# A change to a kernel

A Trainium2 kernel in raw Bass. Each change is traced through the code before it is run; then its result is given, and at the end why.

## The inputs

From the reference program:

~~~python
kernel_name = 'mk_xattn_ffn_d2_seqx_r8_d050d2'
~~~

The reference program's inputs, by name, type and shape:

~~~text
x: float32 [16, 128, 128]
ctx_1024: float32 [16, 128, 128]
fside_BxSx4_0: float32 [16, 128, 4]
L0_xattn_Wq: float32 [1024, 128]
L0_xattn_bq: float32 [1024]
L0_xattn_Wk: float32 [1024, 128]
L0_xattn_bk: float32 [1024]
L0_xattn_Wv: float32 [1024, 128]
L0_xattn_bv: float32 [1024]
L0_xattn_Wo: float32 [128, 1024]
L0_xattn_bo: float32 [128]
L0_xattn_Wg: float32 [16, 8]
L0_xattn_bg: float32 [16]
L0_ffn_w1: float32 [512, 128]
L0_ffn_b1: float32 [512]
L0_ffn_w2: float32 [128, 512]
L0_ffn_b2: float32 [128]
L1_xattn_igate_kernel: float32 [384, 8]
L1_xattn_igate_bias: float32 [8]
L1_xattn_fgate_kernel: float32 [384, 8]
L1_xattn_fgate_bias: float32 [8]
L1_ffn_router_w: float32 [128, 16]
L1_ffn_gate_w: float32 [16, 128, 64]
L1_ffn_up_w: float32 [16, 128, 64]
L1_ffn_down_w: float32 [16, 64, 128]
L1_ffn_shared_gate_w: float32 [128, 128]
L1_ffn_shared_up_w: float32 [128, 128]
L1_ffn_shared_down_w: float32 [128, 128]
~~~

## The kernel

This version passes the check below. Parts that the changes do not touch are left out, as marked.

~~~python
from contextlib import ExitStack
import math
import concourse.bass as bass
from concourse import mybir
F32 = mybir.dt.float32
BF16 = mybir.dt.bfloat16
F16 = mybir.dt.float16
ALU = mybir.AluOpType
ACT = mybir.ActivationFunctionType
AX = mybir.AxisListType
P = 128
B = 16
# ... lines 13 to 16 left out
HG = 4
# ... lines 18 to 28 left out
E1 = 16
FX = 64
EC = E1 * FX // P
# ... lines 32 to 42 left out
NSPLIT = 3
def after(eng, sem, value):
    if isinstance(value, int) and value <= 0:
        return
    eng.wait_ge(sem, value)
# ... lines 48 to 53 left out
    def add(self, ins):
        self.n += 1
        ins.then_inc(self.sem, 1)
    def sync(self):
        self.eng.wait_ge(self.sem, self.n)
    def then(self, ins):
        self.add(ins)
        self.sync()
# ... lines 62 to 72 left out
def build(nc, T, out, stage):
    ctx = ExitStack()
    with ctx:
        def sb(name, shape, dt=F32, where=ctx):
            return where.enter_context(nc.sbuf_tensor(name, shape, dt))
# ... lines 78 to 81 left out
        identb = sb("identb", [P, P], BF16)
# ... lines 83 to 85 left out
        steps = dict(dve=Order(ctx.enter_context(nc.semaphore("dve_order"))),
                     pool=Order(ctx.enter_context(nc.semaphore("pool_order"))),
                     asked=ctx.enter_context(nc.semaphore("sqrt_asked")),
                     shift=sb("ln_shift", [P, B]),
                     shift_ready=ctx.enter_context(nc.semaphore("ln_shift_ready")),
                     dve_xn=ctx.enter_context(nc.semaphore("dve_xn")),
                     act_xn=ctx.enter_context(nc.semaphore("act_xn")),
                     given=ctx.enter_context(nc.semaphore("sqrt_given")),
                     spent=[])
        later = dict(
# ... lines 96 to 104 left out
            rw=sb("rw", [P, E1]),
            moe_w2=sb("moe_w2", [P, 3, 2, NC, P], F16),
            rw2=sb("rw2", [P, 2, E1], F16),
            rowmax=sb("rowmax", [P, B, 1]),
            gk=sb("gk", [P, 3, 2, H1]),
            gb=sb("gb", [P, 2, H1]),
            gate_in=ctx.enter_context(nc.semaphore("gate_in")),
            ffn_in=ctx.enter_context(nc.semaphore("ffn_in")),
            moe_in=ctx.enter_context(nc.semaphore("moe_in")),
# ... lines 114 to 119 stand in the diff
        with for_attention:
            attention_phases(nc, T, sb, for_attention, x_sb, ctx_sb, ctxT2, ident, identb, bnst, mv, rstd,
                             later, steps)
        for name, shape, dt in (("order_i", [P, E1], mybir.dt.int32), ("desc", [P, E1], F32),
                                ("coefT", [P, B, P], BF16), ("spread", [P, EC, 2, FX], BF16)):
            later[name] = sb(name, shape, dt)
        with ExitStack() as for_mlstm:
            ahead = dict(
# ... lines 128 to 131 left out
                kS_in=for_mlstm.enter_context(nc.semaphore("ml_kS_in")),
                rows_set=for_mlstm.enter_context(nc.semaphore("ml_rows_set")),
            )
            if stage >= 2:
                with ExitStack() as scope:
                    ffn_phase(nc, T, sb, scope, x_sb, ctx_sb, ctxT2, ident, identb, bnst, mv, rstd, steps, later,
                              ahead)
            if stage >= 3:
                with ExitStack() as scope:
                    mlstm_phase(nc, T, sb, scope, x_sb, ctx_sb, ctxT2, ident, identb, bnst, mv, rstd, steps, later,
                                ahead)
        if stage >= 4:
            with ExitStack() as scope:
                moe_phase(nc, sb, scope, x_sb, ident, identb, bnst, mv, rstd, steps, later, out)
        else:
            s_out = ctx.enter_context(nc.semaphore("s_out"))
# ... lines 148 to 152 left out
def attention_phases(nc, T, sb, scope, x_sb, ctx_sb, ctxT2, ident, identb, bnst, mv, rstd, later, steps):
# ... lines 154 to 173 left out
    with ExitStack() as prep:
        prepare_phase(nc, T, sb, prep, x_sb, ctx_sb, ctxT2, ident, identb, bnst, mv, rstd, steps, **buf)
    with ExitStack() as loop:
        attention_loop(nc, T, sb, loop, x_sb, ctxT2, identb, ident, bnst, mv, later, steps, **buf)
def prepare_phase(nc, T, sb, scope, x_sb, ctx_sb, ctxT2, ident, identb, bnst, mv, rstd, steps,
# ... lines 179 to 255 left out
    def flat(a):
        return a.rearrange("p g m -> p (g m)")
# ... lines 258 to 263 left out
    def columns_of_places():
        return place[:, :, 0:2].unsqueeze(3).to_broadcast([P, B, 2, GN])
    def spun_bank(c):
        return psB[:, c % 4].rearrange("p (j h) m -> p j (h m)", j=2)
    with nc.Block() as block:
# ... lines 269 to 277 left out
        def _(act):
# ... lines 279 to 283 left out
            nc.scalar.copy(half_of_kinds(0), columns_of_places()).then_inc(kinds_ready, 1)
            def beta_out(t):
                act.wait_ge(beta_psum, t + 1)
                nc.scalar.copy(beta[:, 4 * t:4 * t + 4], psB[:, t]).then_inc(beta_ready, 1)
# ... lines 288 to 306 left out
            def spun_high(c):
# ... lines 308 to 310 left out
                nc.scalar.copy(spun_hi[:, c % 4], psB[:, c % 4].rearrange("p a m -> p (a m)")
# ... lines 312 to 337 left out
            nc.scalar.copy(spin_hi[:], angle[:]).then_inc(spin_hi_ready, 1)
            nc.scalar.preload_act_table(ACT.Exp)
            act.wait_ge(wave_ready, 1)
            nc.scalar.copy(emb2[:, 0, 0], wave[:, 0]).then_inc(emb_hi, 1)
# ... lines 342 to 348 left out
        def _(pool):
# ... lines 350 to 352 left out
            order.add(g.memset(identb[:], 0.0))
# ... lines 354 to 356 left out
            g.affine_select(out=identb[:], in_=identb[:], compare_op=ALU.not_equal, fill=1.0,
# ... lines 358 to 363 left out
            pool.dma_start(bo_in[:], T["L0_xattn_bo"].rearrange("(o n) -> o n", o=1)
                           .to_broadcast([P, P])).then_inc(bias_in, 16)
# ... lines 366 to 371 left out
            order.then(g.tensor_tensor(kron[:], wgp[:].unsqueeze(2).to_broadcast([P, H0, GN]),
                                       delta32[:].unsqueeze(1).to_broadcast([P, H0, GN]), ALU.mult))
            order.then(g.tensor_copy(kron2[:, 0], kron[:]))
            order.add(g.tensor_tensor(kron2[:, 1], kron[:], kron2[:, 0], ALU.subtract))
            pool.wait_ge(lnshift_ready, 1)
            for t in range(4):
                b = 4 * t + 2
                g.tensor_scalar(xn[:, b], x_sb[:, b], mv[:, b, 0:1], rstd[:, b:b + 1],
                                ALU.subtract, ALU.mult).then_inc(xn_pool, 1)
            pool.wait_ge(mix2_ready, 1)
            g.tensor_tensor(mixer[:], mix2[:].unsqueeze(2).to_broadcast([P, H0, HALF, TERMS]),
                            batch8[:].unsqueeze(1).unsqueeze(3).to_broadcast([P, H0, HALF, TERMS]),
                            ALU.mult).then_inc(mixer_ready, 1)
            pool.wait_ge(emb_hi, 1)
            order.add(g.tensor_tensor(emb2[:, 0, 1], wave[:, 0], emb2[:, 0, 0], ALU.subtract))
            pool.wait_ge(spin2_ready, 1)
            order.add(g.tensor_tensor(spin[:].rearrange("p (j q) m -> p j q m", j=2),
                                      spin2[:].rearrange("p (j m) -> p j m", j=2).unsqueeze(2)
                                      .to_broadcast([P, 2, HALF, P]),
                                      batch8[:].unsqueeze(1).unsqueeze(3).to_broadcast([P, 2, HALF, P]), ALU.mult))
        @block.vector
        def _(dve):
# ... lines 394 to 399 left out
            v.tensor_copy(repeat[:].rearrange("p g (k n) -> p g k n", n=GN),
                          ident[:].rearrange("p (g n) -> p g n", n=GN).unsqueeze(2)
                          .to_broadcast([P, NG, NG, GN])).then_inc(repeat_ready, 1)
            dve.wait_ge(box_in, 16)
            order.add(v.tensor_tensor(place[:, :, 0:2], box[:, :, 0:2], box[:, :, 2:4], ALU.add))
            order.add(v.tensor_tensor(place[:, :, 2:4], box[:, :, 2:4], box[:, :, 0:2], ALU.subtract))
# ... lines 406 to 414 left out
            for part in range(NSPLIT):
                order.add(v.tensor_copy(sizes[:, :, 4 * part:4 * part + 4].rearrange("p b (t d) -> p b t d", d=2),
                                        area[:].unsqueeze(3).to_broadcast([P, B, 2, 2])))
            order.sync()
            v.engine_nop().then_inc(sizes_ready, 1)
            order.add(v.tensor_reduce(wave4[:], term[:, 0:12].rearrange("p (a f) -> p f a", a=NSPLIT),
# ... lines 421 to 428 left out
            for a, kind in enumerate((6, 2)):
                order.add(v.tensor_copy(wide[:, a, 0:12].rearrange("h (n t d) -> h n t d", n=NSPLIT, d=2),
                                        wgh[:, kind:kind + 2].unsqueeze(1).unsqueeze(3)
                                        .to_broadcast([H0, NSPLIT, 2, 2])))
            order.add(v.tensor_copy(wide[:, 0, 12:14], wgh[:, 8:9].to_broadcast([H0, 2])))
            for k in range(2):
                order.add(v.tensor_copy(wgk[:, 2 * k:2 * k + 2], wgh[:, 4 * k:4 * k + 2].unsqueeze(2)
                                        .to_broadcast([H0, 2, GN])))
            order.sync()
            v.tensor_copy(wider[:], wide[:].unsqueeze(2).to_broadcast([H0, 2, HALF, TERMS])
# ... lines 439 to 441 left out
            order.then(v.tensor_tensor(picked[:], picks, kind2[:].unsqueeze(1).to_broadcast([P, NG * B * 2, 2]),
# ... lines 443 to 452 left out
            for b in range(2):
                for g in range(NG):
                    order.add(v.tensor_scalar(arg[:, b, g], beta[:, b], alpha[:, b, g:g + 1], gamma[:, b, g:g + 1],
                                              ALU.subtract, ALU.mult))
# ... lines 457 to 483 left out
            def low_half(n):
                dve.wait_ge(hi_ready, n + 1)
                hi, lo, up = halves(n)
                v.scalar_tensor_tensor(out=lo, in0=psT[:, n % 3], scalar=up, in1=hi, op0=ALU.mult,
                                       op1=ALU.subtract).then_inc(lo_ready, 1)
# ... lines 489 to 496 left out
            v.scalar_tensor_tensor(out=flat(mix2[:]), in0=flat(mix_hi[:]), scalar=less_mix[:, 0:1],
                                   in1=flat(mix[:, 0]), op0=ALU.mult, op1=ALU.add).then_inc(mix2_ready, 1)
# ... lines 499 to 506 left out
            v.scalar_tensor_tensor(out=rounds[:], in0=rounds[:], scalar=ROUND, in1=turned[:], op0=ALU.subtract,
                                   op1=ALU.subtract).then_inc(rounds_ready, 1)
# ... lines 509 to 513 left out
            v.scalar_tensor_tensor(out=flat(whole[:].rearrange("p b g m -> p (b g) m")),
                                   in0=flat(whole[:].rearrange("p b g m -> p (b g) m")), scalar=ROUND,
                                   in1=flat(turns[:].rearrange("p b g m -> p (b g) m")), op0=ALU.subtract,
                                   op1=ALU.subtract).then_inc(frac_ready, 1)
            for t in range(4):
                for b in range(4 * t, 4 * t + XN_DVE):
                    v.tensor_scalar(xn[:, b], x_sb[:, b], mv[:, b, 0:1], rstd[:, b:b + 1],
                                    ALU.subtract, ALU.mult).then_inc(xn_dve, 1)
# ... lines 522 to 626 left out
def attention_loop(nc, T, sb, scope, x_sb, ctxT2, identb, ident, bnst, mv, later, steps,
                   xT2, wT2, woT, kron2, spin, spun, biasT, bo_row, beta, alpha, gamma, least2,
                   arg, turns, whole, wave, emb2, vx2):
    def sem(name):
        return scope.enter_context(nc.semaphore(name))
# ... lines 632 to 634 left out
    prob = sb("prob", [P, 2, HG, P], F32, scope)
# ... lines 636 to 640 left out
    def bank(name):
        return scope.enter_context(nc.psum_tensor(name, [P, HG, P], F32))
# ... lines 643 to 669 left out
    def flat(a):
        return a.rearrange("p g m -> p (g m)")
    def pair_flat(a):
        return a.rearrange("p b g m -> p (b g m)")
    with nc.Block() as block:
# ... lines 675 to 691 left out
        def _(pool):
            nc.clear_and_free_semaphores(steps["spent"])
            def gated():
                pool.sem_inc(pool_gate, 1)
            def low_emb(g, par):
                pool.wait_ge(emb_hi, g)
                gated()
                nc.gpsimd.tensor_tensor(emb2[:, par, 1], wave[:, par], emb2[:, par, 0],
                                        ALU.subtract).then_inc(emb_lo_odd if par else emb_lo_even, 2)
            def low_gprob(b, u):
                pool.wait_ge(gphi_ready, UN * b + u + 1)
                gated()
                nc.gpsimd.tensor_tensor(gprob2[:, u % 2, 1], gprob[:, u % 2], gprob2[:, u % 2, 0],
                                        ALU.subtract).then_inc(gplo_ready, 1)
            def add_bias(t):
                rows = x_sb[:, 4 * t:4 * t + 4]
# ... lines 708 to 720 left out
        def _(pe):
            mm_ = nc.tensor.matmul
# ... lines 723 to 873 left out
        def _(act):
# ... lines 875 to 886 left out
            def attT_out(b, half, frm):
                act.wait_ge(attT_psum, 2 * b + half + 1)
                after(act, op_psum, b)
                nc.scalar.copy(attT[:, 4 * half:4 * half + 4], aux[frm][:]).then_inc(attT_ready, 1)
            def gprob_hi(b, u):
                act.wait_ge(gprob_ready, UN * b + u + 1)
                after(act, pv_psum, UN * b + u - 1)
                nc.scalar.copy(gprob2[:, u % 2, 0], gprob[:, u % 2]).then_inc(gphi_ready, 1)
# ... lines 895 to 908 left out
            def high_emb(g, par):
                after(act, wave_ready, g - 1)
                after(act, geo_psum, UN * (g - 1))
                nc.scalar.copy(emb2[:, par, 0], wave[:, par]).then_inc(emb_hi, 1)
# ... lines 913 to 962 left out
        def _(dve):
# ... lines 964 to 988 left out
            def v_lo(b, par, half):
                dve.wait_ge(vhi_ready, 2 * b + half + 1)
                v.tensor_tensor(vx2[:, par, 1, 8 * half:8 * half + 8, 0:DK],
                                aux[half][:].rearrange("p a m -> p (a m)").rearrange("p (h e) -> p h e", e=DK),
                                vx2[:, par, 0, 8 * half:8 * half + 8, 0:DK], ALU.subtract).then_inc(v_ready, 1)
# ... lines 994 to 1016 left out
            def fraction(g, par):
                dve.wait_ge(whole_ready, g - 1)
                dve.wait_ge(turns_ready, g - 1)
                v.scalar_tensor_tensor(out=flat(whole[:, par]), in0=flat(whole[:, par]), scalar=ROUND,
                                       in1=flat(turns[:, par]), op0=ALU.subtract,
                                       op1=ALU.subtract).then_inc(frac_ready, 1)
# ... lines 1023 to 1108 left out
def layernorm_all(v, steps, count, order, dve, first, bnst, mv, rstd, eps=LN_EPS):
# ... lines 1110 to 1117 left out
def dve_normalises(v, steps, t, xn, x_sb, mv, rstd):
    for b in range(4 * t, 4 * t + 4 - ACT_XN):
        v.tensor_scalar(xn[:, b], x_sb[:, b], mv[:, b, 0:1], rstd[:, b:b + 1],
                        ALU.subtract, ALU.mult).then_inc(steps["dve_xn"], 1)
# ... lines 1122 to 1131 left out
def stack_part(eng, dest, halves, place, part, sem, chunks=range(GH1)):
    for c in chunks:
        for a in range(2):
            row = HW1 * (2 * c + a)
            at = 64 * a + HW1 * place
            eng.dma_start(dest[at:at + HW1, c], halves[row:row + HW1, part]).then_inc(sem, 16)
def ffn_phase(nc, T, sb, scope, x_sb, ctx_sb, ctxT2, ident, identb, bnst, mv, rstd, steps, later, ahead):
    TG = 4
    NT = B // TG
    BY_ACT = (2, 2, 2, FC)
    def sem(name):
        return scope.enter_context(nc.semaphore(name))
# ... lines 1144 to 1163 left out
    psY = [scope.enter_context(nc.psum_tensor(f"psFY{i}", [P, TG * P], F32)) for i in range(2)]
# ... lines 1165 to 1174 left out
    with nc.Block() as block:
        @block.sync
        def _(sp):
            gk, gb, w_in = later["gk"], later["gb"], later["gate_in"]
            for k, name in enumerate(("L1_xattn_igate", "L1_xattn_fgate")):
                with nc.allow_non_contiguous_dma(reason="small gate weights, once"):
                    sp.dma_start(gk[:, :, k], T[name + "_kernel"].rearrange("(s p) h -> p s h", p=P)).then_inc(w_in, 16)
                sp.dma_start(gb[:, k], T[name + "_bias"].rearrange("(o h) -> o h", o=1)
                             .to_broadcast([P, H1])).then_inc(w_in, 16)
# ... lines 1184 to 1192 left out
        def _(act):
# ... lines 1194 to 1196 left out
            nc.scalar.copy(q1T[:], psW[:, :, 0:P]).then_inc(qT_ready, 1)
            act_normalises(nc, act, steps, 1, xn, x_sb, rstd)
            act.wait_ge(qT_psum, 2)
            nc.scalar.copy(q2T[:], psW[:, :, 0:P]).then_inc(qT_ready, 1)
# ... lines 1201 to 1220 left out
            for t in range(NT):
# ... lines 1222 to 1224 left out
                nc.scalar.activation(xf[:, t % 2], psY[t % 2][:], ACT.Identity, bias=sc2[:, 1:2],
# ... lines 1226 to 1229 left out
            nc.scalar.copy(ahead["v2"][:, 0, :, :, 0:HW1], ctx_sb[:].rearrange("p b (h e) -> p b h e", h=H1))
        @block.vector
        def _(dve):
# ... lines 1233 to 1244 left out
            order.then(v.tensor_tensor(rowmax, rowmax, mv[:, :, 0], ALU.subtract))
# ... lines 1246 to 1251 left out
            def quant_bias(bias, sc, rc):
# ... lines 1253 to 1255 left out
                order.then(v.tensor_scalar(bias, bias, ROUND, None, ALU.subtract))
                order.then(v.tensor_tensor(bias, bias, sc, ALU.mult))
            for t in range(NT):
                dve.wait_ge(xf_ready, t + 1)
                order.then(v.tensor_scalar(xf[:, t % 2], xf[:, t % 2], 255.0, ROUND, ALU.min, ALU.add))
                v.tensor_scalar(xq[:, TG * t:TG * t + TG].rearrange("p b d -> p (b d)"), xf[:, t % 2], ROUND,
                                None, ALU.subtract).then_inc(xq_ready, 1)
# ... lines 1263 to 1275 left out
            def whole(t):
                order.sync()
                dve.wait_ge(hr_ready, sum(BY_ACT[:t + 1]))
                v.tensor_scalar(hq[:, t], hid[:, t], ROUND, 255.0, ALU.subtract, ALU.min).then_inc(hq_ready, 1)
# ... lines 1280 to 1304 left out
        def _(pe):
            mm_ = nc.tensor.matmul
            def widest(k):
                pe.wait_ge(top_ready, k + 1)
                mm_(psR[:], top[:, k:k + 1].to_broadcast([P, P]), ident[:], start=True,
                    stop=True).then_inc(top_psum, 1)
            for k, q in enumerate((q1, q2)):
# ... lines 1312 to 1314 left out
                for c in range(FC):
                    mm = nc.tensor.transpose(psW[:, c, 0:P], q[:, c], identb[:])
# ... lines 1317 to 1327 left out
            for t in range(NT):
                pe.wait_ge(xq_ready, t + 1)
                for c in range(FC):
# ... lines 1331 to 1333 left out
                    mm_(psH[n % 2][:], q1T[:, c], xq[:, TG * t:TG * t + TG], start=True,
                        stop=True).then_inc(h_psum, 1)
            widest(1)
            def second(t):
# ... lines 1338 to 1340 left out
                for c in range(FC):
                    mm = mm_(psY[t % 2][:], q2T[:, c], hq[:, t, c], start=(c == 0), stop=(c == FC - 1))
# ... lines 1343 to 1355 left out
def mlstm_phase(nc, T, sb, scope, x_sb, ctx_sb, ctxT2, ident, identb, bnst, mv, rstd, steps, later, ahead):
# ... lines 1357 to 1362 left out
    def sem(name):
        return scope.enter_context(nc.semaphore(name))
# ... lines 1365 to 1378 left out
    peak3 = sb("peak3", [P, NSPLIT, P], BF16, scope)
    gain3 = sb("gain3", [P, NSPLIT, P], BF16, scope)
# ... lines 1381 to 1399 left out
    with ExitStack() as prep, nc.Block() as block:
# ... lines 1401 to 1412 left out
        def _(sp):
# ... lines 1414 to 1416 left out
            sp.wait_ge(parts_ready, NSPLIT)
            sp.wait_ge(ahead["rows_set"], 2)
            for part in range(NSPLIT):
                sp.dma_start(rows_of(rowX, part), peak3[:, part]).then_inc(peak_in, 16)
        @block.gpsimd
        def _(pool):
# ... lines 1423 to 1434 left out
            order.then(g.tensor_tensor(gain_left[:], gain[:], gain3[:, 0], ALU.subtract))
            order.then(g.tensor_copy(gain3[:, 1], gain_left[:]))
            order.then(g.tensor_tensor(gain_left[:], gain_left[:], gain3[:, 1], ALU.subtract))
            g.tensor_copy(gain3[:, 2], gain_left[:]).then_inc(gain_parts, 1)
        @block.scalar
        def _(act):
# ... lines 1441 to 1444 left out
            for t in range(4):
                act.wait_ge(qT_psum, t + 1)
                nc.scalar.copy(qT2[:, 0, 4 * t:4 * t + 4], psT[t % 2][:]).then_inc(qhi_ready, 1)
# ... lines 1448 to 1459 left out
            for part in range(NSPLIT):
                act.dma_start(rows_of(rowW, NSPLIT + part), gain3[:, part]).then_inc(gain_in, 16)
        @block.vector
        def _(dve):
# ... lines 1464 to 1468 left out
            v.scalar_tensor_tensor(out=gk2[:, 1], in0=flat_gk, scalar=W_UP, in1=gk2[:, 0], op0=ALU.mult,
                                   op1=ALU.subtract).then_inc(gk_ready, 1)
# ... lines 1471 to 1477 left out
            for t in range(4):
                dve.wait_ge(qhi_ready, t + 1)
                v.tensor_tensor(qT2[:, 1, 4 * t:4 * t + 4], psT[t % 2][:], qT2[:, 0, 4 * t:4 * t + 4],
                                ALU.subtract).then_inc(qlo_ready, 1)
            dve.wait_ge(gate_psum, 1)
            for k in range(2):
                for odd in range(2):
                    v.scalar_tensor_tensor(out=gates[:, k, odd].rearrange("p r j c -> p c (r j)"),
                                           in0=psI[:, HALF * odd:HALF * odd + HALF, k].rearrange("p c r j -> p c (r j)"),
                                           scalar=1.0 / W_UP, in1=gb_turned[:, k].unsqueeze(1).to_broadcast([P, HALF, H1]),
# ... lines 1488 to 1493 left out
            order.then(v.tensor_tensor(low[:], low[:], soft[:], ALU.subtract))
            order.then(v.tensor_tensor_scan(csum[:], ones[:], low[:], 0.0, ALU.mult, ALU.add))
            v.tensor_tensor(gain[:], psF[:, 0], csum[:], ALU.subtract).then_inc(gain_ready, 1)
# ... lines 1497 to 1500 left out
            for part in range(NSPLIT):
                v.tensor_copy(peak3[:, part], peak[:]).then_inc(parts_ready, 1)
                dve.wait_ge(parts_ready, part + 1)
                if part < NSPLIT - 1:
                    order.then(v.tensor_tensor(peak[:], peak[:], peak3[:, part], ALU.subtract))
        @block.tensor
        def _(pe):
            mm_ = nc.tensor.matmul
            def gate_products(b, s, src):
                for x_part, w_part in PARTS:
                    mm = mm_(psI[:, place(b)], src[:, x_part, b],
# ... lines 1512 to 1536 left out
    with ExitStack() as loop, nc.Block() as block:
# ... lines 1538 to 1545 left out
        def flat(a):
            return a.rearrange("p j n -> p (j n)")
        @block.gpsimd
        def _(pool):
            order = steps["pool"].on(pool)
            made_at = (2, 4, 6, 8, 10)
            order.add(nc.gpsimd.tensor_tensor(v2[:, 1, :, :, 0:HW1], ctx_sb[:].rearrange("p b (h e) -> p b h e", h=H1),
                                              v2[:, 0, :, :, 0:HW1], ALU.subtract))
            def routing_constants(b):
                spread, order_i = later["spread"], later["order_i"]
                if b == made_at[0]:
# ... lines 1557 to 1564 stand in the diff
                    order.then(nc.gpsimd.affine_select(out=spread[:], in_=spread[:], compare_op=ALU.not_equal,
# ... lines 1566 to 1572 stand in the diff
                    nc.gpsimd.tensor_tensor(cmat2[:, b % 3, 1, g], cmat[:, b % 2, g], cmat2[:, b % 3, 0, g],
                                            ALU.subtract).then_inc(clo_ready, 1)
                routing_constants(b)
            for t in range(4):
                bs = slice(4 * t, 4 * t + 4)
                pool.wait_ge(y_ready, t + 1)
                nc.gpsimd.tensor_tensor(x_sb[:, bs], x_sb[:, bs], xn[:, bs], ALU.add).then_inc(x_ready, 1)
        @block.tensor
        def _(pe):
            mm_ = nc.tensor.matmul
            def exponents(b):
                for g in range(G):
                    n = G * b + g
                    after(pe, d_ready, n - RING + 1)
                    mm_(psA[n % RING][:], identb[:], future[:].unsqueeze(1).to_broadcast([P, GH, P]), start=True,
                        stop=False, skip_group_check=True)
                if b == 0:
                    pe.wait_ge(peak_in, 16 * NSPLIT)
                    pe.wait_ge(gain_in, 16 * NSPLIT)
                for j in range(GH):
                    for g in range(G):
                        at = 32 * (2 * (b % 2) + g)
                        mm = mm_(psA[(G * b + g) % RING][:, j], rowW[at:at + 2 * NSPLIT, j, b // 2],
                                 rowX[at:at + 2 * NSPLIT, j, b // 2], start=False, stop=(j == GH - 1),
# ... lines 1597 to 1599 left out
            def scores(b):
                after(pe, c_ready, G * b + 1 - RING + 1)
                for j in range(GH):
                    for g in range(G):
                        at = 64 * g
                        mm = mm_(psS[(G * b + g) % RING][:, j], kS[at:at + STACK, j, b], qS[at:at + STACK, j, b],
# ... lines 1606 to 1608 left out
            def values(b):
                pe.wait_ge(clo_ready, G * b + G)
                after(pe, n_ready, b - 1)
                for h in range(H1):
                    for c_part, v_part in PARTS:
                        mm = mm_(psN[b % 2][:, h], cmat2[:, b % 3, c_part, h % 2, h // 2], v2[:, v_part, b, h],
# ... lines 1615 to 1628 left out
        def _(act):
            def decays(b):
                for g in range(G):
                    n = G * b + g
                    act.wait_ge(a_psum, n + 1)
                    after(act, c_ready, n - G + 1)
                    nc.scalar.activation(decay[:, g], psA[n % RING][:], ACT.Exp).then_inc(d_ready, 1)
            def high(b, g):
                act.wait_ge(c_ready, G * b + g + 1)
                after(act, n_psum, b - 2)
                nc.scalar.copy(cmat2[:, b % 3, 0, g], cmat[:, b % 2, g]).then_inc(chi_ready, 1)
            def sums(b):
                act.wait_ge(n_psum, b + 1)
                nc.scalar.copy(num[:, b], psN[b % 2][:]).then_inc(n_ready, 1)
# ... lines 1643 to 1653 left out
        def _(dve):
            v = nc.vector
            def weigh(b, g):
# ... lines 1657 to 1659 left out
                after(dve, clo_ready, n - 2 * G + 1)
                v.scalar_tensor_tensor(out=flat(cmat[:, b % 2, g]), in0=flat(psS[n % RING][:]), scalar=HW1 ** -0.5,
                                       in1=flat(decay[:, g]), op0=ALU.mult, op1=ALU.mult).then_inc(c_ready, 1)
            def squares(b):
                par = b % 2
                dve.wait_ge(n_ready, b + 1)
                after(dve, ms_ready, b - 1)
# ... lines 1667 to 1671 left out
            def low_weights(n):
                raw, hi, lo = expert_halves(later)[n]
                dve.wait_ge(later["moe_hi"], n + 1)
                v.scalar_tensor_tensor(out=lo, in0=raw, scalar=W_UP, in1=hi, op0=ALU.mult,
                                       op1=ALU.subtract).then_inc(later["moe_lo"], 1)
# ... lines 1677 to 1710 left out
            for t in range(4):
                bs = slice(4 * t, 4 * t + 4)
                v.tensor_tensor(xn[:, bs].rearrange("p b (h e) -> p b h e", h=H1), num[:, bs, :, 0:HW1],
                                factor[:, bs].unsqueeze(3).to_broadcast([P, 4, H1, HW1]),
# ... lines 1715 to 1720 left out
def moe_phase(nc, sb, scope, x_sb, ident, identb, bnst, mv, rstd, steps, later, out):
    TG = 4
    NT = B // TG
    K3 = NSPLIT * E1
    RING = 4
    BANKS = 2
# ... lines 1727 to 1729 left out
    def sem(name):
        return scope.enter_context(nc.semaphore(name))
    w2 = later["moe_w2"]
    rw2 = later["rw2"]
    desc, coefT, spread, const_ready = (later[k] for k in ("desc", "coefT", "spread", "moe_const"))
    xn = sb("xn4", [P, B, P], F32, scope)
    xT2 = sb("xTe2", [P, 2, B, P], F16, scope)
    prob = sb("prob4", [P, B, E1], F32, scope)
    best = sb("best", [P, B], F32, scope)
# ... lines 1739 to 1745 stand in the diff
    inter2 = sb("inter2", [P, RING, 2, TG * P], F16, scope)
    sh_g = sb("sh_g", [P, NT, TG * P], F32, scope)
    sh_u = sb("sh_u", [P, NT, TG * P], F32, scope)
    sh_inter = sb("sh_inter", [P, NT, TG * P], F32, scope)
    sh_inter2 = sb("sh_inter2", [P, NT, 2, TG * P], F16, scope)
    psG = [scope.enter_context(nc.psum_tensor(f"psEG{i}", [P, TG * P], F32)) for i in range(BANKS)]
    psU = [scope.enter_context(nc.psum_tensor(f"psEU{i}", [P, TG * P], F32)) for i in range(BANKS)]
    psC = [scope.enter_context(nc.psum_tensor(f"psEC{i}", [P, TG * P], F32)) for i in range(BANKS)]
    psY = [scope.enter_context(nc.psum_tensor(f"psEY{i}", [P, TG, P], F32)) for i in range(2)]
    psR = psC[0][:, 0:B * E1].rearrange("p (b e) -> p b e", b=B)
# ... lines 1756 to 1758 left out
    coef_ready, coef_psum, coefT_ready = sem("moe_coef_ready"), sem("moe_coef_psum"), sem("moe_coefT_ready")
    sh_read, sh_made, sh_hi, sh_lo = (sem(n) for n in ("moe_sh_read", "moe_sh_made", "moe_sh_hi", "moe_sh_lo"))
    gu_psum, g_ready, prod_ready, c_psum, inter_ready, hi_ready, lo_ready, down_done, y_ready, stored = (
        sem(n) for n in ("moe_gu_psum", "moe_g_ready", "moe_prod_ready", "moe_c_psum", "moe_inter_ready",
                         "moe_hi_ready", "moe_lo_ready", "moe_down_done", "moe_y_ready", "moe_stored"))
# ... lines 1764 to 1770 stand in the diff
    def flat(a):
        return a.rearrange("p b d -> p (b d)")
    with nc.Block() as block:
        @block.sync
        def _(sp):
# ... lines 1776 to 1781 left out
        def _(pool):
# ... lines 1783 to 1785 left out
            def shared_low(t):
                pool.wait_ge(sh_hi, t + 1)
                nc.gpsimd.tensor_tensor(sh_inter2[:, t, 1], sh_inter[:, t], sh_inter2[:, t, 0],
                                        ALU.subtract).then_inc(sh_lo, 1)
            def low(n):
                ring = n % RING
                pool.wait_ge(hi_ready, n + 1)
                nc.gpsimd.tensor_tensor(inter2[:, ring, 1], inter[:, ring], inter2[:, ring, 0],
                                        ALU.subtract).then_inc(lo_ready, 1)
# ... lines 1795 to 1806 left out
        def _(act):
# ... lines 1808 to 1811 left out
            for t in range(NT):
                act.wait_ge(xT_psum, t + 1)
                nc.scalar.copy(xT2[:, 0, TG * t:TG * t + TG], turned(t)).then_inc(xhi_ready, 1)
            act.wait_ge(shifted, 1)
            nc.scalar.activation(prob[:], rest[:], ACT.Exp, scale=1.0 / W_UP).then_inc(exp_ready, 1)
            nc.scalar.preload_act_table(ACT.Silu)
            def shared(t):
                act.wait_ge(gu_psum, t + 1)
                nc.scalar.activation(sh_g[:, t], psG[t % BANKS][:], ACT.Silu, scale=1.0 / W_UP)
                nc.scalar.copy(sh_u[:, t], psU[t % BANKS][:]).then_inc(sh_read, 1)
            def shared_high(t):
                act.wait_ge(sh_made, t + 1)
# ... lines 1824 to 1830 stand in the diff
                nc.scalar.activation(act_g[:, n % RING], psG[n % BANKS][:], ACT.Silu,
                                     scale=1.0 / W_UP).then_inc(g_ready, 1)
            def high(n):
                act.wait_ge(inter_ready, n + 1)
                if n >= RING:
                    act.wait_ge(down_done, downs(n - RING))
                nc.scalar.copy(inter2[:, n % RING, 0], inter[:, n % RING]).then_inc(hi_ready, 1)
            for t in range(NT):
                shared(t)
            for n in range(BANKS):
# ... lines 1841 to 1846 left out
            for n in range(EC * NT):
                t, e = divmod(n, EC)
                if n >= BANKS:
                    gate(n)
                if n:
                    high(n - 1)
                if t < NT - 1 and e == SHARED_AT + 2:
                    shared_high(t + 1)
            high(EC * NT - 1)
        @block.vector
# ... lines 1857 to 1862 stand in the diff
            for t in range(NT):
                dve.wait_ge(xhi_ready, t + 1)
                v.tensor_tensor(xT2[:, 1, TG * t:TG * t + TG], turned(t), xT2[:, 0, TG * t:TG * t + TG],
                                ALU.subtract).then_inc(xlo_ready, 1)
            wide = [P, B, E1]
            def over(col):
                return col[:].unsqueeze(2).to_broadcast(wide)
            dve.wait_ge(r_psum, 1)
# ... lines 1871 to 1877 stand in the diff
                                                      in0=pick[:, 0].rearrange("p b e -> p (b e)"), scalar=-1e30,
                                                      in1=rest[:].rearrange("p b e -> p (b e)"),
                                                      op0=ALU.mult, op1=ALU.add))
                    order.then(v.tensor_reduce(best[:], key[:], AX.X, ALU.max))
                    order.then(v.tensor_tensor(key[:], key[:], over(best), ALU.is_equal))
                else:
                    order.then(v.tensor_scalar(key[:], rest[:], 0.0, None, ALU.is_equal))
                order.then(v.tensor_tensor(key[:], key[:], desc[:].unsqueeze(1).to_broadcast(wide), ALU.mult))
                order.then(v.tensor_reduce(best[:], key[:], AX.X, ALU.max))
                order.then(v.tensor_tensor(pick[:, k], key[:], over(best), ALU.is_equal))
            dve.wait_ge(exp_ready, 1)
            order.add(v.tensor_reduce(best[:], prob[:], AX.X, ALU.add))
            order.then(v.tensor_tensor(pick[:, 0], pick[:, 0], pick[:, 1], ALU.add))
            order.add(v.tensor_tensor(prob[:], prob[:], pick[:, 0], ALU.mult))
            order.then(v.reciprocal(best[:], best[:]))
            order.then(v.tensor_tensor(prob[:], prob[:], over(best), ALU.mult))
            for part in range(NSPLIT):
                order.then(v.tensor_copy(coef3[:, :, part], prob[:]))
                if part < NSPLIT - 1:
                    order.then(v.tensor_tensor(prob[:], prob[:], coef3[:, :, part], ALU.subtract))
            v.engine_nop().then_inc(coef_ready, 1)
            def residual(t):
                dve.wait_ge(down_done, (EC + 1) * (t + 1))
                xs = flat(x_sb[:, TG * t:TG * t + TG])
                v.scalar_tensor_tensor(out=xs, in0=flat(psY[t % 2][:]), scalar=W_UP ** -2, in1=xs,
                                       op0=ALU.mult, op1=ALU.add).then_inc(y_ready, 1)
            for n in range(EC * NT):
                t, e = divmod(n, EC)
                dve.wait_ge(g_ready, n + 1)
                v.tensor_tensor(prod[:, n % RING], act_g[:, n % RING], psU[n % BANKS][:],
# ... lines 1908 to 1911 left out
                dve.wait_ge(c_psum, n + 1)
                after(dve, lo_ready, n - RING + 1)
                v.tensor_tensor(inter[:, n % RING], prod[:, n % RING], psC[n % BANKS][:],
                                ALU.mult).then_inc(inter_ready, 1)
            dve.wait_ge(lo_ready, EC * NT - 2)
            for n in (EC * NT - 2, EC * NT - 1):
                dve.wait_ge(hi_ready, n + 1)
                v.tensor_tensor(inter2[:, n % RING, 1], inter[:, n % RING], inter2[:, n % RING, 0],
                                ALU.subtract).then_inc(lo_ready, 1)
            residual(NT - 1)
        @block.tensor
        def _(pe):
            mm_ = nc.tensor.matmul
# ... lines 1925 to 1932 left out
            for b in range(B):
                for x_part, w_part in PARTS:
                    mm = mm_(psR[:, b], xT2[:, x_part, b], rw2[:, w_part], start=(b == 0 and x_part + w_part == 0),
                             stop=(b == B - 1 and x_part == 1), skip_group_check=True)
            mm.then_inc(r_psum, 1)
            def products(e, t, bank):
                for kind, banks in ((0, psG), (1, psU)):
                    for w_part, x_part in PARTS:
                        mm = mm_(banks[bank][:], w2[:, kind, w_part, e], xT2[:, x_part, TG * t:TG * t + TG],
                                 start=(w_part + x_part == 0), stop=(w_part == 1))
                mm.then_inc(gu_psum, 1)
            def down(t, e, halves, begin, end):
                for j in range(TG):
                    for i_part, w_part in PARTS:
                        mm = mm_(psY[t % 2][:, j], halves[:, i_part, j * P:(j + 1) * P], w2[:, 2, w_part, e],
# ... lines 1948 to 1950 left out
            def shared(t):
                after(pe, sh_read, t - BANKS + 1)
                products(NC - 1, t, t % BANKS)
            def shared_down(t):
                pe.wait_ge(sh_lo, t + 1)
                if t == 0:
                    pe.wait_ge(coefT_ready, NT)
                if t < NT - 1:
                    after(pe, y_ready, t - 1)
                down(t, NC - 1, sh_inter2[:, t], t < NT - 1, False)
            def routed(n):
                if n < BANKS:
                    pe.wait_ge(sh_read, NT + n - BANKS + 1)
                else:
                    pe.wait_ge(prod_ready, n - BANKS + 1)
                products(n % EC, n // EC, n % BANKS)
            def coefficients(n):
# ... lines 1968 to 1976 stand in the diff
                    after(pe, y_ready, t - 1)
                pe.wait_ge(lo_ready, n + 1)
                down(t, e, inter2[:, n % RING], t == NT - 1 and e == 0, e == EC - 1)
# ... lines 1980 to 1986 stand in the diff
            for n in range(BANKS):
                routed(n)
# ... lines 1989 to 2008 stand in the diff
                routed_down(n)
_INS = ['x', 'ctx_1024', 'fside_BxSx4_0', 'L0_xattn_Wq', 'L0_xattn_bq', 'L0_xattn_Wk', 'L0_xattn_bk',
        'L0_xattn_Wv', 'L0_xattn_bv', 'L0_xattn_Wo', 'L0_xattn_bo', 'L0_xattn_Wg', 'L0_xattn_bg',
        'L0_ffn_w1', 'L0_ffn_b1', 'L0_ffn_w2', 'L0_ffn_b2', 'L1_xattn_igate_kernel', 'L1_xattn_igate_bias',
        'L1_xattn_fgate_kernel', 'L1_xattn_fgate_bias', 'L1_ffn_router_w', 'L1_ffn_gate_w', 'L1_ffn_up_w',
# ... lines 2014 to 2031 left out
~~~

## The check

Each version is built for the chip and then run in the instruction-level simulator with its race detector on. The run must end, and the outputs must be finite and agree with the reference within bounds. A version can fail by a data race, a semaphore race, a deadlock, NaN or inf, wrong values, a read of memory that it has not written, or a refusal by the build. The simulator fills memory that was never written with NaN and refuses most reads of bytes that still belong to an earlier tile.

## Change 1, to the kernel above

~~~diff
--- before.py
+++ after.py
@@ -114,6 +114,7 @@
             moe_hi=ctx.enter_context(nc.semaphore("moe_hi")),
             moe_lo=ctx.enter_context(nc.semaphore("moe_lo")),
             moe_const=ctx.enter_context(nc.semaphore("moe_const")),
+            spread_in=ctx.enter_context(nc.semaphore("moe_spread_in")),
             q_ready=ctx.enter_context(nc.semaphore("ffn_q_ready")),
         )
         for_attention = ExitStack()
@@ -1557,8 +1558,6 @@
                     order.add(nc.gpsimd.iota(order_i[:], pattern=[[-1, E1]], base=E1, channel_multiplier=0))
                     order.add(nc.gpsimd.memset(spread[:], 0.0))
                 if b == made_at[1]:
-                    order.add(nc.gpsimd.memset(later["coefT"][:], 0.0))
-                    order.sync()
                     nc.gpsimd.tensor_copy(later["desc"][:], order_i[:]).then_inc(later["moe_const"], 1)
                 if b in made_at[2:]:
                     part = made_at.index(b) - 2
@@ -1566,7 +1565,9 @@
                                                        fill=1.0, base=-E1 * part,
                                                        pattern=[[-2, EC], [-1, 2], [0, FX]], channel_multiplier=1))
                 if b == made_at[-1]:
-                    pool.sem_inc(later["moe_const"], 1)
+                    order.sync()
+                    pool.dma_start(spread[P // 2:P // 2 + NSPLIT * E1], spread[0:NSPLIT * E1]
+                                   ).then_inc(later["spread_in"], 16)
             for b in range(B):
                 for g in range(G):
                     pool.wait_ge(chi_ready, G * b + g + 1)
@@ -1739,7 +1740,7 @@
     key = sb("key", [P, B, E1], F32, scope)
     pick = sb("pick", [P, 2, B, E1], F32, scope)
     rest = sb("rest", [P, B, E1], F32, scope)
-    coef3 = sb("coef3", [P, B, NSPLIT, E1], BF16, scope)
+    coef3 = sb("coef3", [P, B, NSPLIT + 1, E1], BF16, scope)
     act_g = sb("act_g", [P, RING, TG * P], F32, scope)
     prod = sb("prod", [P, RING, TG * P], F32, scope)
     inter = sb("inter", [P, RING, TG * P], F32, scope)
@@ -1764,7 +1765,7 @@
     def turned(t):
         return psG[t % 2][:].rearrange("p (b d) -> p b d", b=TG)
     def coef_bank(t):
-        return flat(psY[1 - t % 2][:]).bitcast(BF16)[0:K3, TG * P * (t // 2):TG * P * (t // 2) + TG * P]
+        return flat(psY[1 - t % 2][:]).bitcast(BF16)[:, TG * P * (t // 2):TG * P * (t // 2) + TG * P]
     def downs(n):
         t, e = divmod(n, EC)
         return (EC + 1) * t + e + (2 if t < NT - 1 or e >= EC - 2 else 1)
@@ -1824,7 +1825,7 @@
                 nc.scalar.copy(sh_inter2[:, t, 0], sh_inter[:, t]).then_inc(sh_hi, 1)
             def coefT_out(t):
                 act.wait_ge(coef_psum, t + 1)
-                nc.scalar.copy(flat(coefT[0:K3, TG * t:TG * t + TG]), coef_bank(t)).then_inc(coefT_ready, 1)
+                nc.scalar.copy(flat(coefT[:, TG * t:TG * t + TG]), coef_bank(t)).then_inc(coefT_ready, 1)
             def gate(n):
                 act.wait_ge(gu_psum, NT + n + 1)
                 after(act, prod_ready, n - RING + 1)
@@ -1857,6 +1858,7 @@
         def _(dve):
             v = nc.vector
             order = steps["dve"].on(dve)
+            order.add(v.memset(coef3[:, :, NSPLIT], 0.0))
             layernorm_all(v, steps, 5, order, dve, B - TG, bnst, mv, rstd)
             for t in range(NT):
                 dve_normalises(v, steps, t, xn, x_sb, mv, rstd)
@@ -1871,7 +1873,7 @@
             order.then(v.tensor_reduce(best[:], psR, AX.X, ALU.max))
             order.then(v.tensor_tensor(rest[:], psR, over(best), ALU.subtract))
             dve.sem_inc(shifted, 1)
-            dve.wait_ge(const_ready, 2)
+            dve.wait_ge(const_ready, 1)
             for k in range(2):
                 if k:
                     order.then(v.scalar_tensor_tensor(out=key[:].rearrange("p b e -> p (b e)"),
@@ -1968,9 +1970,11 @@
                 t, e = divmod(n, EC)
                 if e == 0:
                     pe.wait_ge(coefT_ready, t + 1)
-                after(pe, inter_ready, n - BANKS + 1)
-                mm_(psC[n % BANKS][:], spread[:, e].rearrange("k a f -> k (a f)"), coefT[:, TG * t:TG * t + TG],
-                    start=True, stop=True).then_inc(c_psum, 1)
+                after(pe, inter_ready, n)
+                for z in range(BANKS):
+                    rows = slice(z * P // 2, z * P // 2 + K3)
+                    mm_(psC[(n + z) % BANKS][:], spread[rows, e + z].rearrange("k a f -> k (a f)"),
+                        coefT[rows, TG * t:TG * t + TG], start=True, stop=True).then_inc(c_psum, 1)
             def routed_down(n):
                 t, e = divmod(n, EC)
                 if e == 0:
@@ -1980,7 +1984,8 @@
             def turn_coefficients(t):
                 for j in range(TG):
                     mm = nc.tensor.transpose(coef_bank(t)[:, P * j:P * j + P],
-                                             coef3[:, TG * t + j].rearrange("p k e -> p (k e)"), identb[:])
+                                             coef3[:, TG * t + j].rearrange("p k e -> p (k e)").unsqueeze(1)
+                                             .to_broadcast([P, 2, P // 2]), identb[:])
                 mm.then_inc(coef_psum, 1)
             for t in range(NT):
                 shared(t)
@@ -1989,20 +1994,21 @@
             pe.wait_ge(coef_ready, 1)
             turn_coefficients(0)
             turn_coefficients(1)
-            pe.wait_ge(const_ready, 2)
-            for n in range(BANKS):
-                coefficients(n)
+            pe.wait_ge(const_ready, 1)
+            pe.wait_ge(later["spread_in"], 16)
+            coefficients(0)
             for t in (2, 3):
                 pe.wait_ge(coefT_ready, t - 1)
                 turn_coefficients(t)
             for n in range(EC * NT):
                 if n >= BANKS:
                     routed(n)
-                    coefficients(n)
                 if n >= LAG:
                     if (n - LAG) % EC == 0 and n - LAG < EC * (NT - 1):
                         shared_down((n - LAG) // EC)
                     routed_down(n - LAG)
+                if n >= BANKS and n % BANKS == 0:
+                    coefficients(n)
             for n in range(EC * NT - LAG, EC * NT):
                 if n == EC * NT - 2:
                     shared_down(NT - 1)
~~~

### Trace

1. The hunks in order.
 - A new semaphore `spread_in`.
 - Pool, `routing_constants`: at `made_at[1]` the memset of `coefT` and an `order.sync()` go. At `made_at[-1]` the `sem_inc` becomes `order.sync()` plus a DMA of `spread` rows 0:48 to rows 64:112.
 - `coef3` grows to [P, 16, 4, 16] BF16.
 - `coef_bank` covers all 128 partitions.
 - The ACT copy writes all rows of `coefT`.
 - DVE memsets `coef3[:, :, 3]`.
 - DVE waits for `const_ready` 1 instead of 2.
 - `coefficients(n)` issues two matmuls on row tiles 0 and 64 into psC[0] and psC[1].
 - `turn_coefficients` transposes a doubled [P, 2, 64] view.
 - PE waits for `const_ready` 1 and `spread_in` 16. One coefficients call serves two values of n and comes after the downs.

2. Constants. E1 = 16, FX = 64, EC = 16*64/128 = 8, K3 = 48. From `at = 32 * (2 * (b % 2) + g)`, G is 2.

3. Contents of `spread`. Parts 0, 1 and 2 run at b = 6, 8, 10, and fill 1 where p = 16*part + 2e + a, so rows 0 to 47 hold the pattern. The DMA copies them to 64:112. The last affine_select is an `order.then`, so the source is complete before the DMA is issued. PE waits for the full 16, and the Trainium skill's DMA page says only the full count means that the data has landed. The DMA and its readers are closed.

4. Contents of `coefT`. A transpose of 2*64 columns gives rows 0:48 as the parts, 48:64 as zeros, 64:112 as the parts again and 112:128 as zeros. The zeros come from the DVE memset, counted in `order` and so covered by each later `order.then` before `coef_ready`. All 128 rows are written by `coefT_out`, so the removed memset is not missed here. The bf16 output has 128 unit-step columns, an even run.

5. Row tiles. For n = 0, z = 0 uses rows 0:48 with `spread[.., 0]` into psC[0], and z = 1 uses rows 64:112 with `spread[.., 1]` into psC[1]. The last call, n = 30, has e = 6 and e+z = 7, within 8. n is always even, so each row tile has its own bank, and two row tiles never meet in one bank. psC[0] also holds `psR`; DVE's reads of it precede `coef_ready`, which PE waits for. Values agree with the old 128-row contraction, whose extra rows were zero.

6. Can the new PE order deadlock? `coefficients(n)` waits `inter_ready` >= n.
 - n = 0 needs no `inter_ready` wait and yields c_psum 1 and 2.
 - n = 2 needs inter 0 and 1, whose products and c_psum are there.
 - n = 3 needs prod_ready 2, and DVE gets that after inter 0.
 - n = 16 needs inter 15, with c_psum 16 issued at n = 14. ACT's gate(15) follows high(13), which needs down 9; PE has issued downs up to 16 - LAG, enough for LAG <= 7. The old order gave the same bound.
 - n = 30 is alike, and `routed(31)` needs only prod 29.
 LAG's line is left out, and no tighter need appears than before. c_psum counts one per matmul in program order, so DVE's `c_psum, n + 1` still matches.

7. Bank reuse. psC[n % 2] and psC[(n+1) % 2] were last read by inter n-2 and n-1, and `after(pe, inter_ready, n)` covers both. For turns 2 and 3, `pe.wait_ge(coefT_ready, t - 1)` covers ACT's read of the same psY bank.

8. Operands. The doubled view is a three-dimensional stationary AP with a step of 0; its partitions come from dim 0, and `top[:, k:k+1].to_broadcast([P, P])` is already a broadcast stationary operand. Whether the builder takes the three-dimensional form in a transpose is not shown. `coef3` grows by 16*16*2 = 512 bytes per partition; the total cannot be formed.

9. The removed `order.sync()`. At b = 2 Pool issues `order.add(nc.gpsimd.iota(order_i[:], ...` and `order.add(nc.gpsimd.memset(spread[:], 0.0))`. `add` only increments; it does not wait. At b = 4 the code is now directly `nc.gpsimd.tensor_copy(later["desc"][:], order_i[:])`. Formerly the sync between them waited for the iota's increment. What orders the iota before its reader now?

10. Candidate: Pool's waits for `chi_ready` in between. At b = 4, g = 1 it waits for chi_ready 10, hence c_ready 10, from `weigh` with n = 9. That waits `after(dve, clo_ready, n - 2 * G + 1)` = 6, which is the subtract of b = 2, g = 1. In the loop that subtract comes before `routing_constants(2)`, so before the iota. ACT's `after(act, n_psum, b - 2)` = 2 reaches only values(1). No printed chain observes the iota or a later Pool instruction. PE's interleaving in the loop is left out.

11. Does program order on Pool suffice? The Trainium skill's GPSIMD page says that completion gates only what waits on the semaphore and does not hold back the next Pool instruction. Here each core reads its own partitions, so the chip would likely give the right bytes. The check is by a race detector, though, and this kernel awaits dependent Pool steps by semaphore, as in `order.then(g.tensor_copy(gain3[:, 1], gain_left[:]))`.

12. The memset of `spread` and the first affine_select at b = 6 lose the same wait. There chi_ready 14 goes back to clo_ready 10, a subtract issued after the memset, so that pair is ordered only by an indirect same-queue argument.

13. Weighing. The arithmetic, banks, counts and DMA hold. The iota to `desc` copy at b = 4 is a read after write with no visible wait, and it occurs in the mLSTM loop, before the MoE phase. Forecast: a data race on `order_i`, with the chance that the detector accepts same-queue Pool order; a build refusal of the doubled transpose operand is the lesser risk.

Verdict before the run: it fails with a data race (chance of passing: 35 in 100).

### Result

The version was refused by the build.

~~~text
AssertionError: matmul: the stationary operand (lhsT) lowers to [[1024, 128], [0, 2], [1, 64]], which must be a [K, M] pattern with exactly one free dimension (got 3 dims including the partition dim); slice or rearrange lhsT so its free dims merge (the compiler back end: "RHS AP can only have one free dimension")
  line 146, in build: moe_phase(nc, sb, scope, x_sb, ident, identb, bnst, mv, rstd, steps, later, out)
  line 1924, in moe_phase: @block.tensor
  line 1995, in _: turn_coefficients(0)
  line 1986, in turn_coefficients: mm = nc.tensor.transpose(coef_bank(t)[:, P * j:P * j + P],
~~~

## Trying a fix

The refusal comes from `turn_coefficients(0)`. Its `coef3` slice is 4 * 16 = 64 contiguous columns, and the change's `.unsqueeze(1).to_broadcast([P, 2, P // 2])` repeats them with step 0, giving the message's `[[1024, 128], [0, 2], [1, 64]]`. Two free dimensions merge only where the outer step is 64, so for one transpose of both copies the copies must stand in memory. One repair supplies 128 contiguous columns: `coef3` gets a dimension of 2, and the part copies and the zero fill write both halves. Doubling there keeps one full-height transpose. No other printed stationary operand has this form. Steps 9 and 12 name a separate slip: without the removed `order.sync()`, no visible wait puts the iota before the `desc` copy or the `spread` memset before the first `affine_select`. That wait returns; the `coefT` memset stays out.

~~~diff
--- before.py
+++ after.py
@@ -1559,4 +1559,5 @@
                     order.add(nc.gpsimd.memset(spread[:], 0.0))
                 if b == made_at[1]:
+                    order.sync()
                     nc.gpsimd.tensor_copy(later["desc"][:], order_i[:]).then_inc(later["moe_const"], 1)
                 if b in made_at[2:]:
@@ -1741,5 +1742,5 @@
     pick = sb("pick", [P, 2, B, E1], F32, scope)
     rest = sb("rest", [P, B, E1], F32, scope)
-    coef3 = sb("coef3", [P, B, NSPLIT + 1, E1], BF16, scope)
+    coef3 = sb("coef3", [P, B, 2, NSPLIT + 1, E1], BF16, scope)
     act_g = sb("act_g", [P, RING, TG * P], F32, scope)
     prod = sb("prod", [P, RING, TG * P], F32, scope)
@@ -1859,5 +1860,5 @@
             v = nc.vector
             order = steps["dve"].on(dve)
-            order.add(v.memset(coef3[:, :, NSPLIT], 0.0))
+            order.add(v.memset(coef3[:, :, :, NSPLIT], 0.0))
             layernorm_all(v, steps, 5, order, dve, B - TG, bnst, mv, rstd)
             for t in range(NT):
@@ -1895,7 +1896,7 @@
             order.then(v.tensor_tensor(prob[:], prob[:], over(best), ALU.mult))
             for part in range(NSPLIT):
-                order.then(v.tensor_copy(coef3[:, :, part], prob[:]))
+                order.then(v.tensor_copy(coef3[:, :, :, part], prob[:].unsqueeze(2).to_broadcast([P, B, 2, E1])))
                 if part < NSPLIT - 1:
-                    order.then(v.tensor_tensor(prob[:], prob[:], coef3[:, :, part], ALU.subtract))
+                    order.then(v.tensor_tensor(prob[:], prob[:], coef3[:, :, 0, part], ALU.subtract))
             v.engine_nop().then_inc(coef_ready, 1)
             def residual(t):
@@ -1985,6 +1986,5 @@
                 for j in range(TG):
                     mm = nc.tensor.transpose(coef_bank(t)[:, P * j:P * j + P],
-                                             coef3[:, TG * t + j].rearrange("p k e -> p (k e)").unsqueeze(1)
-                                             .to_broadcast([P, 2, P // 2]), identb[:])
+                                             coef3[:, TG * t + j].rearrange("p a k e -> p (a k e)"), identb[:])
                 mm.then_inc(coef_psum, 1)
             for t in range(NT):
~~~

Each batch of `coef3` is now 2 * 4 * 16 = 128 contiguous columns, so the stationary operand lowers to one free dimension, with parts at rows 0:48 and 64:112 after the transpose. The semaphore counts of the change stay as they were, and the restored wait is on Pool's own earlier steps. `coef3` grows from 2048 to 4096 bytes per partition, a small space risk. A race or a refusal in the two row tiles could still have been hidden. Chance of passing: 80 in 100.

The patched version passed the check.

The run confirms that the stored doubling is accepted and that counts, values and space hold; the patched version was not run on a chip. For the check the patch cures the refusal and keeps the change's row tiles and DMA. It gives up 2048 bytes per partition and the removed `order.sync()`. No run tested that wait alone, so its need is not proven.

## Why change 1 failed

The deciding rule comes from the message: the stationary operand of a matmul without `perf_mode=DoubleRow`, which in a transpose is the data itself, must lower to one free dimension. A repeat with step 0 over a run longer than one element never merges into a single stride. Before the change the operand was `rearrange("p k e -> p (k e)")` over NSPLIT * E1 = 48 contiguous elements, which is one free dimension.

On a chip. The build refuses this version, so no program exists and nothing reaches a chip.

The trace in hindsight. Step 8 met the operand and left it: "Whether the builder takes the three-dimensional form in a transpose is not shown." The precedent it cited, `top[:, k:k+1].to_broadcast([P, P])`, has one free dimension of step 0, so it says nothing about a repeated run. The other transpose shown, `q[:, c]` in the FFN phase, indexes one block at a time and gives no precedent for a repeat either. That made the new form the change's riskiest operand. Step 13 forecast a data race on `order_i`, which is not how the version failed, and ranked the refusal as the lesser risk, although a refusal by the build comes before any race can be found.

Steps 9 to 11 found that the removed `order.sync()` leaves the iota and the `desc` copy without a printed wait. The patched version restores that line, but no run had the stored doubling without it, so whether the detector would report a race there stays open. Step 12's pair, the `spread` memset and the first `affine_select`, is covered directly again by the same restored sync. Without it the pair still has the indirect chain that step 12 gives, through the wait that reaches clo_ready 10, so the section on the fix goes too far in saying that no visible wait orders it.

To carry over. When a change gives a matmul without `perf_mode=DoubleRow`, or a transpose, a stationary operand with more than one free dimension, broadcast or not, write out its [step, count] pairs and check that the free dimensions merge into one: a step of 0 over a run longer than one element does not.
